# A change to a kernel

A Trainium2 kernel in raw Bass. Each change is traced through the code before it is run; then its result is given, and at the end why.

## The inputs

From the reference program:

~~~python
kernel_name = 'mk_gnn_ffn_d1_gnn_r8_c108a9'
~~~

The reference program's inputs, by name, type and shape:

~~~text
x: float32 [6250, 256]
src: int32 [206250]
dst: int32 [206250]
L0_gnn_W_heads: float32 [8, 64, 256]
L0_gnn_b_heads: float32 [8, 64]
L0_gnn_a_heads: float32 [8, 128]
L0_gnn_g_heads: float32 [8, 64]
L0_gnn_beta_heads: float32 [8, 64]
L0_gnn_W_out: float32 [256, 512]
L0_gnn_b_out: float32 [256]
L0_gnn_a_out: float32 [512]
L0_gnn_g_out: float32 [256]
L0_gnn_beta_out: float32 [256]
L0_ffn_router_w: float32 [8, 256]
L0_ffn_w1: float32 [8, 256, 256]
L0_ffn_b1: float32 [8, 256]
L0_ffn_w2: float32 [8, 256, 256]
L0_ffn_b2: float32 [8, 256]
~~~

## The kernel

This version passes the check below. Parts that the changes do not touch are left out, as marked.

~~~python
import concourse.bass as bass
from concourse import mybir
from contextlib import ExitStack
FP32 = mybir.dt.float32
BF16 = mybir.dt.bfloat16
FP16 = mybir.dt.float16
I32 = mybir.dt.int32
U16 = mybir.dt.uint16
U32 = mybir.dt.uint32
ALU = mybir.AluOpType
ACT = mybir.ActivationFunctionType
AX = mybir.AxisListType
P = 128
NODES = 6250
FEAT = 256
HEADS = 8
HDIM = 64
HD = HEADS * HDIM
# ... lines 19 to 23 left out
BLOCKS = NODES // NB
CHUNK_BLOCKS = 10
CHUNKS = BLOCKS // CHUNK_BLOCKS
assert CHUNKS * CHUNK_BLOCKS == BLOCKS and CHUNK_BLOCKS % 2 == 0 and BLOCKS % 2 == 0 and BLOCKS <= 64
EP = max(p for p in range(1, P + 1) if EDGES % p == 0)
ECOLS = EDGES // EP
EVEN = 112
assert EVEN % 16 == 0 and EVEN < min(NB, EP)
PARTS = 6
PCOLS = ECOLS // PARTS
assert PARTS * PCOLS == ECOLS
PART_TILES = (EP * PCOLS + 2 * (P - 1) * BLOCKS) // P
GROUP = 4
HALVES = 2
MOST_TILES = (EDGES + P * BLOCKS) // P
LANE_GROUPS = 2
STEPS = -(-MOST_TILES // (GROUP * LANE_GROUPS)) * GROUP * LANE_GROUPS
COLS = -(-STEPS // P) * P
GROUPS = STEPS // GROUP
LANE_RING = 2
LANE_CHUNKS = GROUPS // LANE_GROUPS
assert LANE_CHUNKS * LANE_GROUPS == GROUPS
PIECES = 3
DST_LOW = 1024
# ... lines 48 to 58 stand in the diff
assert LANE_CHUNKS % LANE_RING == 0
EXP_SET = "natural_log_exp_and_others"
ROW1 = HD + HEADS
ROW2 = FEAT + 4
class Chain:
    def __init__(self, eng, sem, base=0):
        self.eng, self.sem, self.base, self.n = eng, sem, base, 0
    def mark(self, ins):
        ins.then_inc(self.sem, 1)
        self.n += 1
    def wait(self):
        self.eng.wait_ge(self.sem, self.base + self.n)
def column(ap, width):
    return ap.unsqueeze(2).to_broadcast([ap.shape[0], ap.shape[1], width])
def middle(ap, count):
    return ap.unsqueeze(1).to_broadcast([ap.shape[0], count, ap.shape[1]])
class Beside:
# ... lines 76 to 78 left out
    def upto(self, step):
        while True:
            ready = [(d, n) for n, d in enumerate(self.due) if d is not None and (step is None or d <= step)]
# ... lines 82 to 85 left out
class Stage:
    def __init__(self, nc, ctx, sems, name):
        self.nc, self.ctx, self.sems, self.name = nc, ctx, sems, name
    def sb(self, name, shape, dt=FP32):
        return self.ctx.enter_context(self.nc.sbuf_tensor(f"{self.name}_{name}", shape, dt))
    def ps(self, name, shape, dt=FP32):
        return self.ctx.enter_context(self.nc.psum_tensor(f"{self.name}_{name}", shape, dt))
    def sem(self, name):
        return self.sems.enter_context(self.nc.semaphore(f"{self.name}_{name}"))
    def block(self):
        return self.ctx.enter_context(self.nc.Block())
def constants(nc, ctx, sems):
    st = Stage(nc, ctx, sems, "const")
    k = {
        "ident": st.sb("ident", [P, P]),
        "iota": st.sb("iota", [P, P]),
# ... lines 102 to 105 left out
    with ExitStack() as inner:
        block = inner.enter_context(nc.Block())
        @block.gpsimd
        def _(pool):
            nc.gpsimd.memset(k["ident"][:, :], 0.0).then_inc(zeroed, 1)
            nc.gpsimd.memset(k["eps"][:, :], LN_EPS)
            nc.gpsimd.iota(k["iota"][:, :], pattern=[[1, P]], base=0, channel_multiplier=0,
                           allow_small_or_imprecise_dtypes=True)
            nc.gpsimd.iota(k["iota_p"][:, :], pattern=[[0, 1]], base=0, channel_multiplier=1,
# ... lines 115 to 119 left out
def project_heads(nc, ctx, sems, k, x, w_heads, b_heads, a_heads, table1, s_src1, banks, spare):
    st = Stage(nc, ctx, sems, "proj")
# ... lines 122 to 128 left out
    w_rows = st.sb("w_rows", [P, HD // P, FEAT])
    w_t = st.sb("w_t", [P, KF, HD])
    a_cols = st.sb("a_cols", [P, HD // P, OUT])
    wa = st.sb("wa", [P, KF, OUT])
    b_col = st.sb("b_col", [P, HD // P])
    b_wide = st.sb("b_wide", [P, HD // P, P])
# ... lines 135 to 138 left out
    wide_ps, small_ps, ps_t, ps_h, ps_s = banks
# ... lines 140 to 182 left out
        dve, seq = nc.vector, Chain(nc.vector, s["vec"])
# ... lines 184 to 206 left out
    def scalar():
# ... lines 208 to 213 left out
        act.dma_start(b_row[:, 0:HD], flat_b.partition_broadcast(P)).then_inc(s["b_loaded"], 16)
# ... lines 215 to 217 left out
        for odd in range(PER_COLUMN):
            at = slice(odd * HDIM, (odd + 1) * HDIM)
            for side in range(2):
                first = side * HEADS + odd
                act.dma_start(flat_a[at, first:first + (HD // P - 1) * (OUT + PER_COLUMN) + 1:OUT + PER_COLUMN],
# ... lines 223 to 233 left out
        act.activation(b_row[:, HD:ROW1], ps_t[:, HEADS:OUT], ACT.Copy).then_inc(s["wa_kept"], 1)
# ... lines 235 to 241 left out
        for when, (what, n) in sorted(steps(), key=lambda one: one[0]):
# ... lines 243 to 258 left out
            else:
# ... lines 260 to 264 left out
                act.activation(rows[0:NB, n % ROWS, 0:HD], ps_h[0:NB, :], ACT.Copy)
                act.activation(rows[0:NB, n % ROWS, HD:ROW1], ps_s[0:NB, HEADS:OUT], ACT.Copy)
                act.activation(s_src1[0:NB, n, :], ps_s[0:NB, 0:HEADS], ACT.Copy).then_inc(s["rows_kept"], 1)
    def tensor():
# ... lines 269 to 271 left out
        for f in range(KF):
            for q in range(HD // P):
# ... lines 274 to 276 left out
        for f in range(KF):
            for q in range(HD // P):
                pe.matmul(small_ps[:, f, 0:OUT], w_rows[:, q, f * P:(f + 1) * P], a_cols[:, q, :], start=q == 0, stop=q == HD // P - 1)
        pe.wait_ge(s["b_widened"], 1)
        for q in range(HD // P):
            ins = pe.matmul(ps_t[:, 0:OUT], b_wide[:, q, :], a_cols[:, q, :], start=q == 0, stop=q == HD // P - 1)
# ... lines 283 to 289 left out
        for when, (what, n) in sorted(steps(), key=lambda one: one[0]):
# ... lines 291 to 307 left out
            else:
                for f in range(KF):
                    ins = pe.matmul(ps_s[0:NB, 0:OUT], normed_t[:, n % 2, f, :], wa[:, f, :], start=f == 0, stop=f == KF - 1)
# ... lines 311 to 319 left out
def sort_edges(nc, sems, k, src, dst, node_of, local_of, step_info, first_row, lane_rows, projection):
    with ExitStack() as ctx:
        st = Stage(nc, ctx, sems, "sort")
# ... lines 323 to 328 left out
        place = st.sb("place", [EP, PARTS, 2, PCOLS])
        flat_place = place[:, :, :, :].rearrange("p a h t -> p (a h t)")
# ... lines 331 to 336 left out
        before = st.sb("before", [P, P])
# ... lines 338 to 375 left out
        assert COLS <= 2048 and 64 * (DST_LOW - 1) < 65536
# ... lines 377 to 379 left out
        assert PCOLS % COLUMNS == 0 and COLUMNS % SLOTS == 0
# ... lines 381 to 387 left out
        packed = st.sb("packed", [P, 2, PART_TILES], FP16)
        TB = -(-PART_TILES // P)
        packed_t = st.sb("packed_t", [P, PARTS, TB, 2, P], FP16)
        reached = st.sb("reached", [P, 2, PART_TILES])
        SWEEPS = PCOLS // COLUMNS
        EVACUATED, TURNED, TURNS_OUT = 1, 2, 4
        assert TURNS_OUT < SWEEPS and TB <= 4
        step_of = st.sb("step_of", [P, PARTS * TB])
        QUARTER = COLS // 4
        def later(row, rows, dt):
            at = member_all[:, row * 2 * COLS:(row + rows) * 2 * COLS]
            return at.bitcast(dt).rearrange("p (r s) -> p r s", r=rows)
        goes_to = later(0, 2, FP32)
        route = member_all[:, 0:2 * COLS].bitcast(FP16).rearrange("p (u s) -> p u s", u=2)
# ... lines 402 to 412 stand in the diff
                 "local_made local_turned lane_kept lanes_stored")
        s = {n: st.sem(n) for n in names.split()}
        ps_a, ps_b = st.ps("ps_a", [P, 2, 512]), st.ps("ps_b", [P, 2, 512])
        ps_c, ps_d = st.ps("ps_c", [P, 2, 512]), st.ps("ps_d", [P, 2, 512])
        ps_r = [ps_b, ps_c]
        works, kept = projection(ctx, (ps_b, ps_c, ps_a[:, 1, :], ps_a[:, 0, :], ps_d[:, 1, :]),
                                 member_all[:, X_AT:X_AT + 4 * CHUNK_BLOCKS * FEAT].bitcast(FP32))
        block = st.block()
        @block.sync
        def _(sp):
            for to, edge_ends, there in ((src_i, src, s["src_loaded"]), (dst_i, dst, s["dst_loaded"])):
                by_row = edge_ends.rearrange("(p t) -> p t", p=EP)
                for at in (slice(0, EVEN), slice(EVEN, EP)):
# ... lines 426 to 430 left out
        @block.gpsimd
        def _(pool):
# ... lines 433 to 444 left out
            nc.gpsimd.iota(count_tiles[:, :], pattern=[[1, COLS]], base=0, channel_multiplier=0, **exact)
            nc.gpsimd.iota(count_all_h[:, :], pattern=[[1, COLS]], base=0, channel_multiplier=0, **exact)
            nc.gpsimd.iota(lanes_h[:, :], pattern=[[1, P]], base=0, channel_multiplier=0, **exact)
# ... lines 448 to 473 left out
        @block.vector
        def _(dve):
# ... lines 476 to 481 left out
            seq.mark(nc.vector.tensor_scalar(high[:, :], high[:, :], MAGIC, None, ALU.add))
            seq.wait()
            seq.mark(nc.vector.tensor_scalar(key[:, :], high[:, :], -MAGIC, None, ALU.add))
            seq.wait()
            def take_targets():
                dve.wait_ge(s["dst_loaded"], 32)
                seq.mark(nc.vector.tensor_scalar(scratch_i[:, :], dst_i[:, :], 10, None, ALU.logical_shift_right))
                nc.vector.tensor_scalar(src_i[:, :], dst_i[:, :], DST_LOW - 1, None, ALU.bitwise_and).then_inc(s["dst_used"], 1)
                dve.wait_ge(s["shaped"], 1)
                nc.vector.tensor_copy(before_b[:, :], before[0:EP, :]).then_inc(s["cast"], 1)
            def numbers():
                yield ranked_at(0, 9)
                seq.mark(nc.vector.tensor_scalar(high[:, :], high[:, :], -MAGIC, -float(NB), ALU.add, ALU.mult))
                yield ranked_at(0, 15)
                seq.wait()
                seq.mark(nc.vector.scalar_tensor_tensor(high[:, :], low[:, :], float(P), high[:, :], ALU.add, ALU.add))
                yield ranked_at(0, 23)
                seq.wait()
                seq.mark(nc.vector.scalar_tensor_tensor(high[:, :], scratch_i[:, :], float(P), high[:, :], ALU.mult, ALU.add))
# ... lines 501 to 506 left out
            for part in range(PARTS):
# ... lines 508 to 511 left out
                for b in range(BLOCKS):
                    nc.vector.tensor_scalar(member[:, b * PCOLS:(b + 1) * PCOLS], key[:, cols], float(b), None, ALU.is_equal)\
# ... lines 514 to 519 left out
                seq.mark(nc.vector.tensor_scalar(left_i[:, :], done_i[:, :], P - 1, None, ALU.bitwise_and))
# ... lines 521 to 528 left out
                seq.mark(nc.vector.scalar_tensor_tensor(count_i[:, :], upto[:, PCOLS - 1:PCOLS], float(P - 1), first_edge[:, :],
# ... lines 530 to 538 left out
                seq.mark(nc.vector.scalar_tensor_tensor(first_edge[:, :], first_tile[:, part:part + 1], float(P), first_edge[:, :],
# ... lines 540 to 543 left out
                seq.mark(nc.vector.tensor_scalar(total[:, :], upto[:, :], 1.0 / 512, MAGIC, ALU.mult, ALU.add))
                seq.wait()
                seq.mark(nc.vector.tensor_scalar(start[0:BLOCKS, :], total[0:BLOCKS, :], -MAGIC, 512.0, ALU.add, ALU.mult))
# ... lines 547 to 551 left out
                for pair in range(PAIRS):
# ... lines 553 to 556 left out
                    nc.vector.copy_predicated(place[:, part, :, :], both.bitcast(U16), ps_r[turn % RANKS][0:EP, :, 0:PCOLS])\
# ... lines 558 to 560 left out
            seq.mark(nc.vector.tensor_scalar(count_i[:, :], done[:, :], float(P - 1), None, ALU.add))
# ... lines 562 to 569 left out
            seq.mark(nc.vector.scalar_tensor_tensor(size_key[:, :], tiles_all[:, :], float(P), k["iota_p"][:, :], ALU.mult, ALU.add))
# ... lines 571 to 574 left out
            seq.mark(nc.vector.tensor_tensor(place_i[:, :].rearrange("p (a t) -> p a t", t=PCOLS), place[:, :, 0, :], place[:, :, 1, :],
# ... lines 576 to 579 left out
            seq.mark(nc.vector.tensor_scalar(scratch_i[:, :], place_i[:, :], P - 1, None, ALU.bitwise_and))
# ... lines 581 to 585 left out
            nc.vector.tensor_scalar(at_rank[:, :], k["iota"][:, 0:BLOCKS], rank_of[:, :], None, ALU.is_equal).then_inc(s["is_compared"], 1)
# ... lines 587 to 598 left out
            nc.vector.tensor_scalar(first_row[:, :], ps_a[0:1, 1, 0:BLOCKS], float(NB), None, ALU.mult)
            nc.vector.tensor_copy(tile[:, :], place_i[:, :]).then_inc(s["lane_known"], 1)
            dve.wait_ge(s["lane_known"], 2)
            def place_steps(part):
                dve.wait_ge(s["step_known"], part + 1)
                for t in range(TB):
                    n = part * TB + t
                    w = min(P, PART_TILES - t * P)
                    seq.mark(nc.vector.tensor_scalar(step_of[0:w, n:n + 1], ps_d[0:w, part % 2, t:t + 1], k["iota_p"][0:w, :],
                                                     float(t * P), ALU.add, ALU.add))
# ... lines 609 to 614 left out
                    if slot not in SCALED:
                        nc.vector.tensor_scalar(by_lane[:, slot, 0, :], lanes_h[:, :], lane[:, value_at], low[:, value_at],
                                                ALU.is_equal, ALU.mult)
                        nc.vector.tensor_scalar(by_lane[:, slot, 1, :], lanes_h[:, :], lane[:, value_at], high[:, value_at],
                                                ALU.is_equal, ALU.mult)
                    nc.vector.tensor_scalar(by_tile[:, slot, :], count_tiles_h[:, :], tile[:, value_at], None, ALU.is_equal)\
                        .then_inc(s["slot_made"], 1)
                if part:
                    place_steps(part - 1)
            place_steps(PARTS - 1)
            seq.wait()
            blocks = block_row[:, 1:STEPS + 1]
            last, here = flags[:, 0, 0:STEPS], flags[:, 1, 0:STEPS]
            def by_group(row):
# ... lines 629 to 662 stand in the diff
                seq.mark(nc.vector.tensor_tensor(place, spread, nowhere, ALU.add))
                yield
                firsts, nexts = by_group(blocks)[:, :, 0], by_group(block_row[:, 1 + GROUP:STEPS + 1])[:, :, 0]
                ended, taken_to = flags[:, 0, 0:GROUPS], flags[:, 0, GROUPS:2 * GROUPS]
                seq.mark(nc.vector.tensor_tensor(ended[:, 0:GROUPS - 1], firsts[:, 0:GROUPS - 1], nexts, ALU.not_equal))
# ... lines 668 to 677 stand in the diff
            for n in range(PARTS * TB):
                w = min(P, PART_TILES - n % TB * P)
                if n >= 2:
                    dve.wait_ge(s["route_used"], n - 1)
                nc.vector.tensor_scalar(route[0:w, n % 2, :], count_all_h[0:w, :], step_of[0:w, n:n + 1], None,
                                        ALU.is_equal).then_inc(s["route_made"], 1)
                if n >= 1:
                    next(numbers_of_banks, None)
                if n % 4 == 3:
                    next(numbers_of_banks, None)
            dve.wait_ge(s["route_used"], PARTS * TB)
            for _ in numbers_of_banks:
                pass
            for half, ps in enumerate((ps_a, ps_b)):
                seq.mark(nc.vector.tensor_scalar(final_i[:, 2 * half * QUARTER:2 * (half + 1) * QUARTER].rearrange("p (q t) -> p q t", q=2),
                                                 ps[:, :, 0:QUARTER], 16.0, k["iota_p"][:, :], ALU.mult, ALU.max))
            seq.wait()
            seq.mark(nc.vector.tensor_scalar(part_i[:, :], final_i[:, :], 17, None, ALU.logical_shift_right))
            seq.mark(nc.vector.tensor_scalar(part2_i[:, :], final_i[:, :], 10, P - 1, ALU.logical_shift_right, ALU.bitwise_and))
            seq.wait()
            seq.mark(nc.vector.tensor_scalar(count_tiles[:, :], part_i[:, :], 0.0, NO_NODE, ALU.is_equal, ALU.mult))
            seq.wait()
            nc.vector.tensor_tensor(local_of[:, :], count_tiles[:, :], part2_i[:, :], ALU.add).then_inc(s["local_made"], 1)
            seq.mark(nc.vector.tensor_scalar(final_i[:, :], final_i[:, :], DST_LOW - 1, None, ALU.bitwise_and))
            dve.wait_ge(s["local_made"], 1)
            seq.mark(nc.vector.tensor_scalar(count_tiles[:, :], part_i[:, :], -1.0, 0.0, ALU.add, ALU.max))
            seq.wait()
            seq.mark(nc.vector.scalar_tensor_tensor(node_of[:, :], count_tiles[:, :], float(DST_LOW), final_i[:, :],
                                                    ALU.mult, ALU.add))
            seq.wait()
        @block.scalar
        def _(act):
            nc.scalar.activation(block_row[:, :], k["iota"][0:1, 0:1].to_broadcast([1, STEPS + 2]), ACT.Copy, bias=-1.0)\
# ... lines 711 to 722 left out
            for q in range(4):
                of_step = (ps_c, ps_d)[q // 2][:, q % 2, 0:QUARTER]
                at, n = q * QUARTER, min(QUARTER, STEPS - q * QUARTER)
# ... lines 726 to 759 left out
            for q, ps in enumerate((ps_c[:, 0, :], ps_c[:, 1, :], ps_d[:, 0, :], ps_d[:, 1, :])):
                n = min(4, COLS // P - 4 * q)
                nc.scalar.activation(lane_t[:, 4 * q:4 * q + n, :], ps[:, 0:n * P].rearrange("p (n l) -> p n l", l=P), ACT.Copy)\
                    .then_inc(s["lane_kept"], 1)
        @block.tensor
        def _(pe):
# ... lines 766 to 822 left out
            def sweep_columns(part, first, last):
                for n in range(part * PCOLS + first * COLUMNS, part * PCOLS + last * COLUMNS):
# ... lines 825 to 828 left out
                    for number, ps in enumerate((ps_a, ps_b)):
                        ins = nc.tensor.matmul(ps[:, part % 2, 0:PART_TILES], by_lane[:, slot, number, :], by_tile[:, slot, :],
# ... lines 831 to 852 left out
            for part in range(PARTS):
                if part >= 2:
                    pe.wait_ge(s["packed_made"], part - 1)
                both_numbers = [ps[:, part % 2, 0:PART_TILES] for ps in (ps_a, ps_b)]
                for ps in both_numbers:
                    nc.tensor.matmul(ps, zeros_h[:, 0:P], zeros_h[:, :], start=True, stop=False)
# ... lines 859 to 864 left out
                for ps in both_numbers:
                    ins = nc.tensor.matmul(ps, zeros_h[:, 0:P], zeros_h[:, :], start=False, stop=True)
# ... lines 867 to 881 left out
                                          local_of[:, t * P:(t + 1) * P], k["ident"][:, :])
            ins.then_inc(s["local_turned"], 1)
def takes_by(step):
    return min(step, ALONE * GROUP) + max(0, -(-step // GROUP) - ALONE)
def done_by(rank):
    return STEPS if rank == BLOCKS - 1 else MOST_TILES * (rank + 1) // BLOCKS
AHEAD = 2
LATE = 8
ADDED_LATE = 3
LATE_OUT = LATE + 2 * GROUP
EACH_TURN = {"zeroed": 1, "split": 4, "is_split": 1, "hot_made": GROUPS, "turn_made": GROUPS, "scored": GROUPS, "reduced": GROUPS,
             "added": GROUPS, "leaky": GROUPS, "is_weight": GROUPS, "brought": GROUPS, "ready": STEPS, "summed": STEPS, "taken": takes_by(STEPS)}
def aggregate_heads(nc, sems, k, s, gathered, lanes_in, table, s_src, node_of, local_of, step_info, lane_rows, sums_of, beside):
    with ExitStack() as ctx:
# ... lines 896 to 904 stand in the diff
        hot = st.sb("hot", [P, HOTS, GROUP, P])
        hot_t = st.sb("hot_t", [P, TURNS, GROUP * P], BF16)
        lanes = st.sb("lanes", [P, LANE_RING, LANE_GROUPS * GROUP * P], BF16)
        pieces = st.sb("pieces", [P, BLOCKS, PIECES, heads], BF16)
        rest = hot[:, :, :, :].rearrange("p u j l -> p (u j l)")[:, 0:2 * BLOCKS * heads]\
            .rearrange("p (n b h) -> p n b h", b=BLOCKS, h=heads)
        score = st.sb("score", [P, 3, GROUP, heads])
# ... lines 912 to 918 stand in the diff
        EACH = PIECES * heads
        SCORES_BEHIND = 1
        emptied = st.sem("emptied")
        works = beside(ctx, s["taken"], s["is_split"])
        block = st.block()
        @block.sync
        def _(sp):
            extra = Beside(*(work() for work in works["sync"]))
            for n in range(LANE_CHUNKS):
                extra.upto((n - LANE_RING - 1) * LANE_GROUPS * GROUP)
                if n >= LANE_RING:
                    sp.wait_ge(s["turn_made"], (n - LANE_RING + 1) * LANE_GROUPS)
                first, count = n * LANE_GROUPS * GROUP, LANE_GROUPS * GROUP
# ... lines 932 to 934 left out
            extra.upto(None)
        @block.gpsimd
        def _(pool):
            for g in range(GROUPS):
                for j in range(GROUP):
                    step = g * GROUP + j
                    if g >= RING and j % 2 == 0:
                        pool.wait_ge(s["summed"], (g - RING) * GROUP + j + 2)
                    nc.gpsimd.indirect_dma_start(
                        out=rows[:, g % RING, j, :], out_offset=None, in_=table[:, :],
                        in_offset=bass.IndirectOffsetOnAxis(ap=node_of[:, step:step + 1], axis=0)).then_inc(gathered[g % RING], 16)
        def take_info(g, engine):
            _, (bank, place) = nc.values_load_multi_w_load_instructions(
# ... lines 948 to 960 stand in the diff
        def _(dve):
            seq = Chain(dve, s["split"])
            extra = Beside(*(work() for work in works["vector"]))
            def make_turn(g):
                n, part = g // LANE_GROUPS, g % LANE_GROUPS
                dve.wait_ge(lanes_in[n % LANE_RING], 16 * (n // LANE_RING + 1))
                if g >= TURNS:
                    dve.wait_ge(s["scored"], g - TURNS + 1)
                nc.vector.tensor_scalar(hot_t[:, g % TURNS, :],
                                        lanes[:, n % LANE_RING, part * GROUP * P:(part + 1) * GROUP * P],
                                        k["iota_p"][:, :], None, ALU.is_equal).then_inc(s["turn_made"], 1)
            def make_hot(g):
                if g >= HOTS:
                    dve.wait_ge(s["summed"], (g - HOTS + 1) * GROUP)
                nc.vector.tensor_tensor(hot[:, g % HOTS, :, :], middle(iota[:, :], GROUP),
                                        column(local_of[:, g * GROUP:(g + 1) * GROUP], P), ALU.is_equal)\
                    .then_inc(s["hot_made"], 1)
# ... lines 978 to 984 stand in the diff
                dve.wait_ge(s["reduced"], g + 1)
                nc.vector.tensor_tensor(score[:, g % 3, :, :], score[:, g % 3, :, :],
                                        rows[:, g % RING, :, width:width + heads], ALU.add).then_inc(s["added"], 1)
            def make_leaky(g):
                dve.wait_ge(s["added"], g + 1)
                flat = score[:, g % 3, :, :].rearrange("p j h -> p (j h)")
                nc.vector.scalar_tensor_tensor(flat, flat, SLOPE, flat, ALU.mult, ALU.max).then_inc(s["leaky"], 1)
            def weigh(g, j):
                by_head = rows[:, g % RING, j, 0:width].rearrange("p (h d) -> p h d", h=heads)
                nc.vector.tensor_tensor(by_head, by_head, column(near[:, g % 2, j, :], width // heads), ALU.mult)\
                    .then_inc(s["ready"], 1)
            nc.vector.memset(zeros[:, :], 0.0).then_inc(s["zeroed"], 1)
            nc.vector.tensor_copy(iota[:, :], k["iota"][:, :])
# ... lines 998 to 1007 left out
            for g in range(TURN_AHEAD):
                make_turn(g)
                if g < AHEAD:
                    make_hot(g)
                if 1 <= g <= AHEAD:
# ... lines 1013 to 1015 left out
            for g in range(GROUPS):
                dve.wait_ge(s["is_weight"], g + 1)
                nc.vector.tensor_copy(near[:, g % 2, :, :], weight[:, g % 3, :, :]).then_inc(s["brought"], 1)
                if g + AHEAD < GROUPS:
                    reduce_pieces(g + AHEAD)
                dve.wait_ge(s["brought"], g + 1)
                weigh(g, 0)
                if g + AHEAD < GROUPS:
                    add_target(g + AHEAD)
                extra.upto(g * GROUP)
                weigh(g, 1)
                if g + AHEAD < GROUPS:
                    make_leaky(g + AHEAD)
# ... lines 1029 to 1034 left out
                if g + AHEAD < GROUPS:
                    make_hot(g + AHEAD)
                extra.upto(g * GROUP + 3)
            extra.upto(None)
        @block.scalar
        def _(act):
# ... lines 1041 to 1044 left out
            def take(bank, place, summed, takes):
                here = banks[:, bass.ds(bank, width)]
                act.wait_ge(s["summed"], summed)
                if takes:
                    act.wait_ge(emptied, takes)
                nc.scalar.activation(sums_of[:, bass.ds(place * width, width)], here, ACT.Copy).then_inc(s["taken"], 1)
                act.wait_ge(s["taken"], takes + 1)
                nc.scalar.activation(here, k["iota"][:, 0:1].to_broadcast([P, width]), ACT.Copy, scale=0.0).then_inc(emptied, 1)
            extra = Beside(*(work() for work in works["scalar"]))
            act.preload_act_table_set(EXP_SET)
            for g in range(AHEAD):
                make_weight(g)
            for g in range(ALONE):
                info = flush_info(g, mybir.EngineType.Activation)
                for j in range(GROUP):
                    step = g * GROUP + j
                    take(info[j], info[GROUP + j], step + 1, step)
                    if j == 1:
                        make_weight(g + AHEAD)
                    extra.upto(step)
            for g in range(ALONE, GROUPS):
                if g + AHEAD < GROUPS:
                    make_weight(g + AHEAD)
                for j in range(GROUP - 1):
                    extra.upto(g * GROUP + j)
                bank, place = take_info(g, mybir.EngineType.Activation)
                take(bank, place, (g + 1) * GROUP, takes_by(g * GROUP))
                extra.upto(g * GROUP + GROUP - 1)
            extra.upto(None)
        @block.tensor
        def _(pe):
            pe.wait_ge(s["zeroed"], 1)
            for b in range(SUM_BANKS):
                for q in range(4):
                    nc.tensor.matmul(banks[:, b * 512 + q * P:b * 512 + (q + 1) * P], zeros[:, :], zeros[:, :], start=True, stop=True)
            pe.wait_ge(s["is_split"], 1)
            blocks = {}
            def source_scores(g):
                if g % IDS == 0:
                    first, count = g * GROUP, min(IDS, GROUPS - g) * GROUP
                    _, found = nc.values_load_multi_w_load_instructions(
                        step_info[0:1, first:first + count], engines=(mybir.EngineType.PE,), min_val=0, max_val=BLOCKS - 1,
# ... lines 1087 to 1098 stand in the diff
                _, found = nc.values_load_multi_w_load_instructions(
                    step_info[64:65, first:first + count], engines=(mybir.EngineType.PE,), min_val=0,
                    max_val=(SUM_BANKS - 1) * 512, skip_runtime_bounds_check_because="the sort writes them within bounds")
                return found
            extra = Beside(*(work() for work in works["tensor"]))
            for g in range(SCORE_AHEAD):
                source_scores(g)
            for g in range(GROUPS):
                info = bank_info(g * 2 * GROUP, GROUP)
                if g >= ALONE:
                    pe.wait_ge(emptied, takes_by((g if g < ALONE + BACK + 1 else g - BACK + 1) * GROUP))
# ... lines 1110 to 1117 stand in the diff
                    if j == SCORES_BEHIND and g + SCORE_AHEAD < GROUPS:
                        source_scores(g + SCORE_AHEAD)
                    extra.upto(step)
            extra.upto(None)
def aggregate_out(nc, sems, k, s, gathered, lanes_in, table, s_src, node_of, local_of, step_info, lane_rows, sums_of, beside, loads):
    with ExitStack() as ctx:
        st = Stage(nc, ctx, sems, "out")
        RING, HOTS, TURNS, BANKS = OUT_RING, 6, 10, 3
        BATCH, LEAD = 4, 6
        BATCHES = GROUPS // BATCH
        assert BATCHES * BATCH == GROUPS
        TURN_AHEAD = LEAD + BATCH
        rows = st.sb("rows", [P, RING, GROUP, ROW2])
        hot = st.sb("hot", [P, HOTS, GROUP, P])
        hot_t = st.sb("hot_t", [P, TURNS, GROUP * P], BF16)
        lanes = st.sb("lanes", [P, LANE_RING, LANE_GROUPS * GROUP * P], BF16)
        pieces = st.sb("pieces", [P, BLOCKS, PIECES], BF16)
# ... lines 1135 to 1138 left out
        banks = st.ps("banks", [P, BANKS, HALVES, FEAT])
        ps_s = st.ps("ps_s", [P, 512])
# ... lines 1141 to 1145 left out
        block = st.block()
        def block_ids(engine, first_group):
            first, count = first_group * GROUP, min(BATCH, GROUPS - first_group) * GROUP
            _, found = nc.values_load_multi_w_load_instructions(
                step_info[96:97, first:first + count], engines=(engine,), min_val=0, max_val=BLOCKS - 1,
                skip_runtime_bounds_check_because="the sort writes them within bounds")
            return [nc.s_assert_within(v, 0, BLOCKS - 1, skip_runtime_bounds_check_because="a block") for v in found]
        @block.sync
# ... lines 1154 to 1168 left out
        @block.gpsimd
        def _(pool):
            for g in range(GROUPS):
                for j in range(GROUP):
                    step = g * GROUP + j
                    if g >= RING and j % HALVES == 0:
                        pool.wait_ge(s["summed"], base["summed"] + (g - RING) * GROUP + j + HALVES)
                    nc.gpsimd.indirect_dma_start(
                        out=rows[:, g % RING, j, :], out_offset=None, in_=table[:, :],
                        in_offset=bass.IndirectOffsetOnAxis(ap=node_of[:, step:step + 1], axis=0)).then_inc(gathered[g % RING], 16)
        @block.vector
        def _(dve):
# ... lines 1181 to 1183 left out
            def make_turn(g):
                n, part = g // LANE_GROUPS, g % LANE_GROUPS
                dve.wait_ge(lanes_in[n % LANE_RING], lanes_base + 16 * (n // LANE_RING + 1))
                if g >= TURNS:
                    dve.wait_ge(s["scored"], base["scored"] + (g - TURNS) // BATCH + 1)
                nc.vector.tensor_scalar(hot_t[:, g % TURNS, :],
                                        lanes[:, n % LANE_RING, part * GROUP * P:(part + 1) * GROUP * P],
                                        k["iota_p"][:, :], None, ALU.is_equal).then_inc(s["turn_made"], 1)
            def reduce_pieces(batch):
                dve.wait_ge(s["scored"], base["scored"] + batch + 1)
                nc.vector.tensor_reduce(picked[:, batch % 2, :],
                                        ps_s[:, 0:BATCH * GROUP * PIECES].rearrange("p (j c) -> p j c", c=PIECES),
                                        AX.X, ALU.add).then_inc(s["reduced"], 1)
            def add_target(g):
                dve.wait_ge(gathered[g % RING], gathered_base[g % RING] + (g // RING + 1) * 16 * GROUP)
                dve.wait_ge(s["reduced"], base["reduced"] + g // BATCH + 1)
# ... lines 1200 to 1205 left out
            def weigh(g, j):
                step = g * GROUP + j
                nc.vector.tensor_scalar(hot[:, g % HOTS, j, :], k["iota"][:, :], local_of[:, step:step + 1],
                                        weight[:, g % 3, j:j + 1], ALU.is_equal, ALU.mult).then_inc(s["ready"], 1)
            def add_bank(run):
                for step in range(run * HALVES, (run + 1) * HALVES):
                    if step % (BATCH * GROUP) == 0:
                        places["now"] = block_ids(mybir.EngineType.DVE, step // GROUP)
                    place = places["now"][step % (BATCH * GROUP)]
                    if step % HALVES == 0:
                        dve.wait_ge(s["summed"], base["summed"] + (run + 1) * HALVES)
                    if step:
                        dve.wait_ge(s["taken"], base["taken"] + step)
                    here = sums_of[:, bass.ds(place * FEAT, FEAT)]
                    nc.vector.tensor_tensor(here, banks[:, run % BANKS, step % HALVES, :], here, ALU.add).then_inc(s["taken"], 1)
# ... lines 1221 to 1233 left out
            for g in range(AHEAD):
# ... lines 1235 to 1237 left out
            for g in range(GROUPS + 2):
                if g < GROUPS:
                    dve.wait_ge(s["is_weight"], base["is_weight"] + g + 1)
                    if g >= HOTS:
                        dve.wait_ge(s["summed"], base["summed"] + (g - HOTS + 1) * GROUP)
                    weigh(g, 0)
                if (g + AHEAD + 1) % BATCH == 0 and g + AHEAD + 1 < GROUPS:
                    reduce_pieces((g + AHEAD + 1) // BATCH)
# ... lines 1246 to 1248 left out
                if g + AHEAD < GROUPS:
                    add_target(g + AHEAD)
                if ADDED_LATE <= g * HALVES < STEPS // HALVES + ADDED_LATE:
# ... lines 1252 to 1255 left out
                if g + AHEAD < GROUPS:
                    make_leaky(g + AHEAD)
# ... lines 1258 to 1262 left out
                if ADDED_LATE <= g * HALVES + 1 < STEPS // HALVES + ADDED_LATE:
# ... lines 1264 to 1266 left out
        @block.scalar
        def _(act):
# ... lines 1269 to 1273 left out
            for g in range(AHEAD):
                make_weight(g)
            for g in range(GROUPS):
                extra.upto(g * GROUP)
                if g + AHEAD < GROUPS:
                    make_weight(g + AHEAD)
                extra.upto(g * GROUP + GROUP - 1)
            extra.upto(None)
        @block.tensor
        def _(pe):
            def source_scores(batch):
                blocks = block_ids(mybir.EngineType.PE, batch * BATCH)
                pe.wait_ge(s["turn_made"], base["turn_made"] + (batch + 1) * BATCH)
                if batch:
                    pe.wait_ge(s["reduced"], base["reduced"] + batch)
                flat = pieces[:, :, :].rearrange("p b c -> p (b c)")
                for n in range(BATCH * GROUP):
                    turn = (batch * BATCH + n // GROUP) % TURNS
                    ins = nc.tensor.matmul(ps_s[:, n * PIECES:(n + 1) * PIECES], hot_t[:, turn, n % GROUP * P:(n % GROUP + 1) * P],
                                           flat[:, bass.ds(blocks[n] * PIECES, PIECES)], start=True, stop=True)
# ... lines 1294 to 1298 left out
            for g in range(GROUPS):
                for j in range(GROUP):
                    step, run = g * GROUP + j, (g * GROUP + j) // HALVES
                    if step % HALVES == 0 and run >= BANKS:
                        pe.wait_ge(s["taken"], base["taken"] + (run - BANKS + 1) * HALVES)
                    pe.wait_ge(s["ready"], base["ready"] + step + 1)
                    nc.tensor.matmul(banks[:, run % BANKS, step % HALVES, :], hot[:, g % HOTS, j, :], rows[:, g % RING, j, 0:FEAT],
# ... lines 1306 to 1308 left out
                    extra.upto(step)
            extra.upto(None)
def project_out(nc, ctx, sems, k, taken, src_split, s_src1, sums1, g_heads, beta_heads, w_out, b_out, a_out, first_row, table2, s_src2):
    st = Stage(nc, ctx, sems, "mid")
    OUT = FEAT + 2
    RQ, KQ = FEAT // P, HD // P
    FRONT = KQ * NB
    SHARES = 4
    work = st.sb("work", [P, RQ, HD])
# ... lines 1318 to 1328 left out
    ps_t, ps_h = st.ps("ps_t", [P, 512]), st.ps("ps_h", [P, 512])
# ... lines 1330 to 1334 left out
    def sync():
# ... lines 1336 to 1349 left out
        for rank in range(BLOCKS):
            yield done_by(rank) + LATE + 32
            sp.wait_ge(s["rows_made"], rank + 1)
            _, (first,) = nc.values_load_multi_w_load_instructions(
                first_row[:, rank:rank + 1], engines=(mybir.EngineType.SP,), min_val=0, max_val=NODES - NB,
                skip_runtime_bounds_check_because="the sort writes them within bounds")
            for at in (slice(0, EVEN), slice(EVEN, NB)):
                sp.dma_start(table2[bass.ds(first + at.start, at.stop - at.start), :], rows[at, :]).then_inc(s["stored"], 16)
        yield STEPS + LATE + 44
        sp.wait_ge(s["stored"], 32 * BLOCKS)
    def vector():
        dve, seq = nc.vector, Chain(nc.vector, s["vec"])
# ... lines 1362 to 1378 left out
        for rank in range(BLOCKS):
# ... lines 1380 to 1382 left out
            for h in range(HEADS):
                seq.mark(dve.bn_stats(stats[:, h, :], sums1[0:NB, rank * HD + h * HDIM:rank * HD + (h + 1) * HDIM]))
# ... lines 1385 to 1419 left out
    def scalar():
        act, seq = nc.scalar, Chain(nc.scalar, s["act_seq"])
# ... lines 1422 to 1430 left out
        for rank in range(BLOCKS):
# ... lines 1432 to 1439 left out
            for part in range(SHARES):
# ... lines 1441 to 1444 left out
                for h in range(part * HEADS // SHARES, (part + 1) * HEADS // SHARES):
                    ins = act.activation(normed[:, h * HDIM:(h + 1) * HDIM], sums1[0:NB, rank * HD + h * HDIM:rank * HD + (h + 1) * HDIM],
# ... lines 1447 to 1505 left out
def experts(nc, ctx, sems, k, taken, loaded, weights_loaded, s_src1, sums2, x, g_out, beta_out, router_w, w1_sb, b1, w2_sb, b2, first_row, out):
    st = Stage(nc, ctx, sems, "moe")
# ... lines 1508 to 1523 left out
        st.sb(n, [NB, 1]) for n in ("root_1", "root_2", "newton", "scale_1", "scale_2", "more", "less"))
# ... lines 1525 to 1530 left out
    ps_h = st.ps("ps_h", [P, 2, 512])
    ps_y, ps_x = st.ps("ps_y", [P, 512]), st.ps("ps_x", [P, 512])
# ... lines 1533 to 1536 left out
    names = ("loaded b_loaded vec act_seq vec_body var_1 is_root_1 is_given is_power is_first var_2 is_root_2 is_base is_token turned "
             "turn_kept logits reduced is_prob combined combine_turned combine_kept router_turned router_kept hidden_made hidden_kept "
# ... lines 1539 to 1547 left out
    def first_node(rank):
        _, (node,) = nc.values_load_multi_w_load_instructions(
            first_row[:, rank:rank + 1], engines=(mybir.EngineType.SP,), min_val=0, max_val=NODES - NB,
            skip_runtime_bounds_check_because="the sort writes them within bounds")
# ... lines 1552 to 1587 left out
    def front_vector():
        dve, seq = nc.vector, Chain(nc.vector, s["vec"])
# ... lines 1590 to 1598 left out
        for rank in range(BLOCKS):
# ... lines 1600 to 1646 left out
            dve.tensor_tensor(probs[:, :, :], logits_ps, column(share[:, :], EXPERTS), ALU.subtract).then_inc(s["reduced"], 1)
# ... lines 1648 to 1668 left out
            for n in range(2):
                seq.mark(dve.tensor_tensor(pick[:, n, :, :], middle(k["iota"][0:NB, 0:EXPERTS], 2),
# ... lines 1671 to 1698 left out
    def front_scalar():
        act, seq = nc.scalar, Chain(nc.scalar, s["act_seq"])
# ... lines 1701 to 1703 left out
        for rank in range(BLOCKS):
# ... lines 1705 to 1723 left out
            act.wait_ge(s["reduced"], pair + 1)
# ... lines 1725 to 1820 left out
def build(nc, t):
    with ExitStack() as ctx, ExitStack() as sems:
# ... lines 1823 to 1825 left out
        node_of = shared.sb("node_of", [P, COLS], I32)
        local_of = shared.sb("local_of", [P, COLS])
        step_info = shared.sb("step_info", [P, GROUPS * 2 * GROUP], I32)
        first_row = shared.sb("first_row", [1, BLOCKS], I32)
        s_src2 = shared.sb("s_src2", [P, BLOCKS])
        table1 = nc.dram_tensor("table1", [NODES, ROW1], FP32, kind="Internal").ap()
        table2 = nc.dram_tensor("table2", [NODES, ROW2], FP32, kind="Internal").ap()
        lane_rows = nc.dram_tensor("lane_rows", [COLS, P], BF16, kind="Internal").ap()
        gnn = {n: t["L0_gnn_" + n] for n in ("W_heads b_heads a_heads g_heads beta_heads W_out b_out a_out g_out beta_out").split()}
        ffn = {n: t["L0_ffn_" + n] for n in "router_w w1 b1 w2 b2".split()}
        def projection(inner, banks, spare):
            return project_heads(nc, inner, sems, k, t["x"], gnn["W_heads"], gnn["b_heads"], gnn["a_heads"], table1, s_src1, banks, spare)
        sort_edges(nc, sems, k, t["src"], t["dst"], node_of, local_of, step_info, first_row, lane_rows, projection)
        agg = {n: shared.sem("agg_" + n) for n in EACH_TURN}
# ... lines 1840 to 1846 stand in the diff
            aggregate_heads(nc, sems, k, agg, gathered, lanes_in, table1, s_src1, node_of, local_of, step_info, lane_rows, sums1, project)
        late = Stage(nc, ctx, sems, "late")
        sums2 = late.sb("sums2", [P, BLOCKS * FEAT])
        w1_sb = late.sb("w1", [P, FEAT // P, EXPERTS, FEAT])
        w2_sb = late.sb("w2", [P, FEAT // P, EXPERTS, FEAT])
        loads = [(sb[:, q, :, :], w[:, q * P:(q + 1) * P, :].rearrange("e p f -> p e f"))
                 for sb, w in ((w1_sb, ffn["w1"]), (w2_sb, ffn["w2"])) for q in range(FEAT // P)]
        def mix(inner, taken, loaded, count):
            return experts(nc, inner, sems, k, taken, loaded, count, s_src1, sums2, t["x"], gnn["g_out"], gnn["beta_out"], ffn["router_w"],
                           w1_sb, ffn["b1"], w2_sb, ffn["b2"], first_row, t["out"])
        aggregate_out(nc, sems, k, agg, gathered, lanes_in, table2, s_src2, node_of, local_of, step_info, lane_rows, sums2, mix, loads)
def kernel(**inputs):
    import numpy as np
    import concourse.bacc as bacc
# ... lines 1861 to 1869 left out
~~~

## The check

Each version is built for the chip and then run in the instruction-level simulator with its race detector on. The run must end, and the outputs must be finite and agree with the reference within bounds. A version can fail by a data race, a semaphore race, a deadlock, NaN or inf, wrong values, a read of memory that it has not written, or a refusal by the build. The simulator fills memory that was never written with NaN and refuses most reads of bytes that still belong to an earlier tile.

## Change 1, to the kernel above

~~~diff
--- before.py
+++ after.py
@@ -48,11 +48,10 @@
 MAGIC = 1.5 * 2.0 ** 23
 TILE_SHIFT = P.bit_length() - 1
 assert 1 << TILE_SHIFT == P
-SUM_BANKS = 4
-assert SUM_BANKS & (SUM_BANKS - 1) == 0
-NOWHERES = 2
+SUM_BANKS = 3
+NOWHERES = 1
 ALONE = -(-3 * BLOCKS // GROUP)
-BACK = 3
+BACK = 2
 NOWHERE = 100000.0
 NO_NODE = 1000.0
 HEADS_RING, OUT_RING = 6, 9
@@ -402,11 +401,12 @@
         final_i, part_i, part2_i = (later(r, 1, I32)[:, 0, :] for r in (2, 3, 4))
         flags = later(5, 2, FP32)[0:1, :, :]
         assert GROUP % NOWHERES == 0
-        nowhere = k["iota"][0:1, BLOCKS:BLOCKS + NOWHERES].unsqueeze(1).unsqueeze(1)\
+        nowhere = k["iota"][0:1, BLOCKS - NOWHERES:BLOCKS].unsqueeze(1).unsqueeze(1)\
             .to_broadcast([1, GROUPS, GROUP // NOWHERES, NOWHERES])
         lane_t = st.sb("lane_t", [P, COLS // P, P], BF16)
         block_row = st.sb("block_row", [1, STEPS + 2])
-        turn_i, before_i = part_i[0:1, 0:STEPS], part2_i[0:1, 0:STEPS]
+        before_i = part2_i[0:1, 0:STEPS]
+        third = later(1, 2, FP32)[0:1, :, 0:STEPS]
         names = ("src_loaded dst_loaded zeroed shaped vec is_member counted totals_out placed_start ranked rank_used prefixed "
                  "numbered lane_made scaled slot_made slot_used swept packed_made packed_turned turn_out reach_made step_made "
                  "step_known route_made route_used block_known row_ready laid_out dst_used cast lane_known is_keyed is_spread is_compared picked "
@@ -629,34 +629,37 @@
                 return row.rearrange("p (g j) -> p g j", j=GROUP)
             def numbers_of(row):
                 return step_info[row:row + 1, :].rearrange("p (g k j) -> p g k j", k=2, j=GROUP)
-            def bank_of(info, block):
-                return nc.vector.tensor_scalar(info, by_group(block), SUM_BANKS - 1, 9, ALU.bitwise_and, ALU.logical_shift_left)
             def bank_numbers():
                 dve.wait_ge(s["block_known"], 4)
                 seq.mark(nc.vector.tensor_copy(step_info[96:97, 0:STEPS], blocks))
                 yield
                 seq.mark(nc.vector.tensor_tensor(last, blocks, block_row[:, 2:STEPS + 2], ALU.not_equal))
                 yield
-                seq.mark(nc.vector.tensor_copy(turn_i, blocks))
-                yield
                 seq.wait()
                 seq.mark(nc.vector.scalar_tensor_tensor(before_i, blocks, -1.0, last, ALU.add, ALU.add))
                 yield
-                seq.mark(bank_of(numbers_of(64)[:, :, 0, :], turn_i))
-                yield
-                seq.wait()
-                seq.mark(bank_of(numbers_of(32)[:, :, 0, :], before_i))
-                yield
-                seq.mark(nc.vector.tensor_scalar(turn_i, blocks, 1.0, None, ALU.add))
-                yield
+                seq.wait()
+                for row, of in enumerate((blocks, before_i)):
+                    seq.mark(nc.vector.tensor_scalar(third[:, row, :], of, 1.0 / SUM_BANKS, MAGIC, ALU.mult, ALU.add))
+                    yield
+                seq.wait()
+                for row in range(2):
+                    seq.mark(nc.vector.tensor_scalar(third[:, row, :], third[:, row, :], -MAGIC, -float(SUM_BANKS), ALU.add, ALU.mult))
+                    yield
+                seq.wait()
+                for row, of in enumerate((blocks, before_i)):
+                    seq.mark(nc.vector.scalar_tensor_tensor(third[:, row, :], of, 1.0, third[:, row, :], ALU.add, ALU.add))
+                    yield
+                seq.wait()
+                for row, kept_at in ((0, 64), (1, 32)):
+                    seq.mark(nc.vector.tensor_scalar(numbers_of(kept_at)[:, :, 0, :], by_group(third[:, row, :]), 512.0, None, ALU.mult))
+                    yield
                 spread = here.rearrange("p (g a b) -> p g a b", a=GROUP // NOWHERES, b=NOWHERES)
                 place = numbers_of(32)[:, :, 1, :].rearrange("p g (a b) -> p g a b", b=NOWHERES)
                 seq.mark(nc.vector.tensor_tensor(spread, blocks.rearrange("p (g a b) -> p g a b", a=GROUP // NOWHERES, b=NOWHERES),
                                                  nowhere, ALU.subtract))
                 yield
                 seq.wait()
-                seq.mark(bank_of(numbers_of(64)[:, :, 1, :], turn_i))
-                yield
                 seq.mark(nc.vector.tensor_tensor(here, here, last, ALU.mult))
                 yield
                 seq.wait()
@@ -668,10 +671,10 @@
                 seq.mark(nc.vector.memset(ended[:, GROUPS - 1:GROUPS], 1.0))
                 yield
                 seq.wait()
-                seq.mark(nc.vector.scalar_tensor_tensor(taken_to, firsts, -float(BLOCKS), ended, ALU.add, ALU.mult))
+                seq.mark(nc.vector.scalar_tensor_tensor(taken_to, firsts, 1.0 - BLOCKS, ended, ALU.add, ALU.mult))
                 yield
                 seq.wait()
-                seq.mark(nc.vector.tensor_scalar(numbers_of(32)[:, ALONE:GROUPS, 1, 0], taken_to[:, ALONE:GROUPS], float(BLOCKS), None,
+                seq.mark(nc.vector.tensor_scalar(numbers_of(32)[:, ALONE:GROUPS, 1, 0], taken_to[:, ALONE:GROUPS], BLOCKS - 1.0, None,
                                                  ALU.add))
             numbers_of_banks = bank_numbers()
             dve.wait_ge(s["step_made"], 1)
@@ -896,9 +899,9 @@
         st = Stage(nc, ctx, sems, "heads")
         row, width, heads = ROW1, HD, HEADS
         RING = HEADS_RING
-        HOTS = 3
-        TURNS = 3
-        SCORE_AHEAD = AHEAD + 1
+        HOTS = 4
+        TURNS = 4
+        SCORE_AHEAD = AHEAD + 2
         TURN_AHEAD = SCORE_AHEAD + 1
         IDS = 4
         rows = st.sb("rows", [P, RING, GROUP, row])
@@ -912,7 +915,7 @@
         weight = st.sb("weight", [P, 3, GROUP, heads])
         zeros = st.sb("zeros", [P, P], BF16)
         banks = st.ps("banks", [P, SUM_BANKS * 512])
-        ps_s = st.ps("ps_s", [P, 512])
+        ps_s = st.ps("ps_s", [P, 2, 512])
         ps_k = st.ps("ps_k", [P, 512])
         near = ps_k[:, 0:2 * GROUP * heads].rearrange("p (u j h) -> p u j h", u=2, h=heads)
         iota = ps_k[:, 512 - P:512]
@@ -948,13 +951,13 @@
                 step_info[32:33, g * 2 * GROUP + GROUP - 1:g * 2 * GROUP + GROUP + 1], engines=(engine,), min_val=0,
                 max_val=SUM_BANKS * 512, skip_runtime_bounds_check_because="the sort writes them within bounds")
             return (nc.s_assert_within(bank, 0, (SUM_BANKS - 1) * 512, skip_runtime_bounds_check_because="a bank"),
-                    nc.s_assert_within(place, 0, BLOCKS + NOWHERES - 1, skip_runtime_bounds_check_because="a block or none"))
+                    nc.s_assert_within(place, 0, BLOCKS - 1, skip_runtime_bounds_check_because="a block or none"))
         def flush_info(g, engine):
             _, found = nc.values_load_multi_w_load_instructions(
                 step_info[32:33, g * 2 * GROUP:(g + 1) * 2 * GROUP], engines=(engine,), min_val=0,
                 max_val=SUM_BANKS * 512, skip_runtime_bounds_check_because="the sort writes them within bounds")
             bank = [nc.s_assert_within(v, 0, (SUM_BANKS - 1) * 512, skip_runtime_bounds_check_because="a bank") for v in found[0:GROUP]]
-            place = [nc.s_assert_within(v, 0, BLOCKS + NOWHERES - 1, skip_runtime_bounds_check_because="a block or none")
+            place = [nc.s_assert_within(v, 0, BLOCKS - 1, skip_runtime_bounds_check_because="a block or none")
                      for v in found[GROUP:2 * GROUP]]
             return bank + place
         @block.vector
@@ -978,7 +981,7 @@
             def reduce_pieces(g):
                 dve.wait_ge(s["scored"], g + 1)
                 nc.vector.tensor_reduce(score[:, g % 3, :, :],
-                                        ps_s[:, 0:GROUP * EACH].rearrange("p (j c h) -> p j h c", c=PIECES, h=heads),
+                                        ps_s[:, g % 2, 0:GROUP * EACH].rearrange("p (j c h) -> p j h c", c=PIECES, h=heads),
                                         AX.X, ALU.add).then_inc(s["reduced"], 1)
             def add_target(g):
                 dve.wait_ge(gathered[g % RING], (g // RING + 1) * 16 * GROUP)
@@ -1087,12 +1090,12 @@
                         skip_runtime_bounds_check_because="the sort writes them within bounds")
                     blocks["now"] = [nc.s_assert_within(v, 0, BLOCKS - 1, skip_runtime_bounds_check_because="a block") for v in found]
                 pe.wait_ge(s["turn_made"], g + 1)
-                if g:
-                    pe.wait_ge(s["reduced"], g)
+                if g >= 2:
+                    pe.wait_ge(s["reduced"], g - 1)
                 flat = pieces[:, :, :, :].rearrange("p b c h -> p (b c h)")
                 for j in range(GROUP):
                     of = blocks["now"][g % IDS * GROUP + j]
-                    ins = nc.tensor.matmul(ps_s[:, j * EACH:(j + 1) * EACH], hot_t[:, g % TURNS, j * P:(j + 1) * P],
+                    ins = nc.tensor.matmul(ps_s[:, g % 2, j * EACH:(j + 1) * EACH], hot_t[:, g % TURNS, j * P:(j + 1) * P],
                                            flat[:, bass.ds(of * EACH, EACH)], start=True, stop=True)
                 ins.then_inc(s["scored"], 1)
             def bank_info(first, count):
@@ -1110,8 +1113,8 @@
                 pe.wait_ge(s["hot_made"], g + 1)
                 for j in range(GROUP):
                     step = g * GROUP + j
-                    if g < ALONE and step >= SUM_BANKS - 1:
-                        pe.wait_ge(emptied, step - SUM_BANKS + 2)
+                    if g < ALONE and step >= SUM_BANKS:
+                        pe.wait_ge(emptied, step - SUM_BANKS + 1)
                     pe.wait_ge(s["ready"], step + 1)
                     nc.tensor.matmul(banks[:, bass.ds(info[j], width)], hot[:, g % HOTS, j, :], rows[:, g % RING, j, 0:width],
                                      start=False, stop=True, skip_group_check=True).then_inc(s["summed"], 1)
@@ -1840,7 +1843,7 @@
         gathered = [shared.sem(f"gathered{u}") for u in range(max(HEADS_RING, OUT_RING))]
         lanes_in = [shared.sem(f"lanes_in{u}") for u in range(LANE_RING)]
         with ExitStack() as heads:
-            sums1 = heads.enter_context(nc.sbuf_tensor("sums1", [P, (BLOCKS + NOWHERES) * HD], FP32))
+            sums1 = heads.enter_context(nc.sbuf_tensor("sums1", [P, BLOCKS * HD], FP32))
             def project(inner, taken, src_split):
                 return project_out(nc, inner, sems, k, taken, src_split, s_src1, sums1, gnn["g_heads"], gnn["beta_heads"], gnn["W_out"], gnn["b_out"],
                                    gnn["a_out"], first_row, table2, s_src2)
~~~

### Trace

1. Hunks in order.
 - Constants: `SUM_BANKS` 4→3, `NOWHERES` 2→1, `BACK` 3→2.
 - Sort views: `nowhere` is now `iota[BLOCKS-1:BLOCKS]`, `turn_i` is gone, and `third = later(1, 2, FP32)` is new.
 - `bank_numbers`: bit-and/shift becomes a rounding modulo 3. The row 64, k=1 numbers are no longer written.
 - `taken_to`: offset BLOCKS → BLOCKS-1.
 - Heads: `HOTS`, `TURNS` 3→4, `SCORE_AHEAD` 3→4, so `TURN_AHEAD` 4→5.
 - `ps_s` becomes two banks, indexed `g % 2` in the reduce and the matmul. The wait on `reduced` goes from g to g-1, from g=2 on.
 - Place asserts become BLOCKS-1.
 - The ALONE-phase `emptied` wait and the size of `sums1` change.

2. Space. PSUM in the heads stage: `banks` 3 + `ps_s` 2 + `ps_k` 1 = 6, with `ps_t` and `ps_h` making 8. It was 4+1+1+2 = 8, so it fits. SBUF: `hot` grows 4·128·4 = 2048 B, `hot_t` grows 512·2 = 1024 B, and `sums1` shrinks 2·512·4 = 4096 B. The net is 1024 B less.

3. Is the modulo right? x·(1/3)+MAGIC rounds to the nearest integer, since the spacing at 1.5·2^23 is 1. Then (v-MAGIC)·(-3), then x+1+that. x=0: 0 → 1. x=1: 0.33→0 → 2. x=2: 0.67→1 → 3-3=0. x=49: 16.33→16 → 50-48=2. x=-1: -0.33→0 → 0. So the bank is (x+1) mod 3, times 512 gives 0, 512 or 1024, inside `(SUM_BANKS - 1) * 512` = 1024. Thirds never tie.

4. Ordering in the generator. `last` is marked, then `seq.wait()`, then `before_i`, then `seq.wait()` before `third` reads it. Each of the three `third` passes is followed by `seq.wait()`. The updates are in place on identical elements. The inputs `blocks`, `before_i` and `third` all start on partition 0, so no two-input op mixes quadrants. The store to rows 64 and 32 has one input. `here` is still written, waited for and then multiplied by `last`.

5. Bytes under `third`: rows 1 and 2 of `member_all`. Row 2 is `final_i`, written only after `for _ in numbers_of_banks`; `third` was last read several waits earlier. Row 1 is the second half of `goes_to`, whose users are left out. The generator starts with `wait_ge(s["block_known"], 4)`, and the route loop, which overwrites the first half, sits after `wait_ge(s["step_made"], 1)`. `route` covers row 0 only, so `third` does not touch it. The printed lines show no later reader of row 1.

6. Does anything miss row 64, k=1? `bank_info(g * 2 * GROUP, GROUP)` loads four values, which are k=0 only. No printed reader of k=1 exists.

7. Junk takes now land in place 49, a real slot. Can they spoil block 49? A non-last take copies the bank of block-1, already emptied, so zeros go to slot 49. The real flush of block 49 is the final take: `ended[GROUPS-1]` is 1.0, firsts=49, so place = (49-49)·1+49, and the bank at j=3 is 49-1+1=49. `done_by(49)` is STEPS, so the reader comes after it. Zeros go first and data last. Within `take`, `wait_ge(s["taken"], takes + 1)` orders successive writes of the slot.

8. Three banks, ALONE phase. PE at step s≥3 waits for `emptied` ≥ s-2, so takes 0..s-3 are finished; the old s-4+2 was the same number. Takes s-2 and s-1 may be in flight.
 - Take s-1 touches block_s - 1 in either case, a different bank.
 - Take s-2 with b=block_{s-2} and last set touches b, while block_s is b+1 or b+2.
 - Take s-2 not last touches b-1, while block_s is b or b+1.
 All are distinct mod 3. The earlier owner of the bank, block_s - 3, ends by s-3 at the latest and is emptied. Step 2 with take 0 follows the same cases.

9. Group phase. ALONE = 38. At g=38 PE waits for 152; at 39, 153; at 40, 154. At g=41, `g - BACK + 1` = 40, `takes_by(160)` = 154: takes of groups ≤ g-2 are done and take g-1 may run. With b the first block of g-1: if it ended, the take touches b and PE writes b+1 or b+2. If not, it touches b-1 and PE writes b or b+1. They are again distinct. Block b+2 reuses the bank of b-1, which ended in group g-2 or earlier and is emptied. This needs at most one change per group, which is what the ALONE split provides with blocks in ascending size. The last group, with all of it block 49, has no change.

10. Accumulation after a ScalarE zero: the Trainium skill, in "PSUM — Partial Sum Buffer", says ScalarE writes leave the `has_written` bits alone and that 0 is the seed safe either way. The initial matmul loop still covers `range(SUM_BANKS)`.

11. `ps_s` halves. [P,2,512] fp32 puts each parity in its own 2 KiB bank. Score g needs `reduced` ≥ g-1, so reduce g-2, the last reader of that bank, is done. PE on g and DVE on g-1 use different banks, which is what the same page asks for.

12. Deadlock at the start? DVE makes turns 0..3, then turn 4 waits for `scored` ≥ 1. PE score 0 needs turn 0 only. Scores 2 and 3 need `reduced` 1 and 2. The prologue branch `1 <= g <= AHEAD` is partly left out, but it is where groups 0 and 1 are prepared, and nothing there needs scores 2 or 3.

13. Steady state. PE at (g, j=1) issues score g+4 needing `reduced` ≥ g+3. Reduce g+2 is issued in DVE iteration g before `weigh(g, 0)`, which PE has already waited for. It needs turn g+4, from iteration g-1. Turn g+5 waits for `scored` ≥ g+2, long met, and its slot (g+1)%4 was last read by score g+1. `make_hot(g+2)` waits for `summed` (g-1)·4, also met.

14. Sync chunks. Turn 2n is needed in DVE iteration 2n-5, step 8n-20; before loading chunk n sync runs `extra.upto` 8n-24. Could sync side work wait for vector work that DVE reaches only later? DVE has run side work through 8n-20. The margin shrank from 8 steps to 4, yet sync stores are due at done_by+LATE+32, an offset that looks late. The producers' due numbers are left out. Chunk 2 for turn 4 needs `turn_made` ≥ 2 and only side work due at -8.

15. Tighter `emptied` against ACT: take g-2 comes after `make_weight(g)`, which needs leaky(g) from DVE iteration g-2 and score g from PE group g-4. No cycle is found.

16. Weighing. The riskiest new access is the reuse of one of three banks while a take is in flight, closed by `wait_ge(emptied, ...)` with the mod-3 cases. The second is junk in slot 49, closed by the final real take. What remains uncertain is the unseen reader of `goes_to` and the side-work due times. The version is expected to pass.

Verdict before the run: it passes the check (chance of passing: 80 in 100).

### Result

The version passed the check. It also gave the right result on a Trainium2 chip.

## Why change 1 passed

A near version failed with a data race:

~~~text
RaceCondition: Single-core race (core 0)
READ(sort_member) without proper synchronization with prior op WRITE(sort_member) which is DVE instruction #3677, but this READ is only synchronized with DVE instructions through #3675.
Prior Instruction I-8137 : DVE TensorScalarPtr wait:S[sort_vec]>=137 out=[dt.int32@sort_member_set+6656:[[12000, 1], [1, 1664]]] in=[dt.float32@sort_block_row_set+1:[[1666, 1], [1, 1664]], -1, dt.float32@sort_member_set+8320:[[12000, 1], [1, 1664]]] op0=AluOpType.add reverse0=False op1=AluOpType.add reverse1=False apply_transpose=False is_tensor_scalar_addr=False is_scalar_tensor_tensor=True is_tensor_tensor_scan=False negate_second_output=False  update:S[sort_vec]++1
[cut]
~~~

From that version to this one:

~~~diff
--- before.py
+++ after.py
@@ -639,4 +639,5 @@
                 seq.mark(nc.vector.scalar_tensor_tensor(before_i, blocks, -1.0, last, ALU.add, ALU.add))
                 yield
+                seq.wait()
                 for row, of in enumerate((blocks, before_i)):
                     seq.mark(nc.vector.tensor_scalar(third[:, row, :], of, 1.0 / SUM_BANKS, MAGIC, ALU.mult, ALU.add))
~~~

The place most easily broken is the new chain in `bank_numbers`. `before_i` is written by `scalar_tensor_tensor(before_i, blocks, -1.0, last, ALU.add, ALU.add)`, and the row 1 trip of the first `third` pass reads it on the same engine. The `seq.wait()` between them keeps it right: it waits on `sort_vec` for every mark so far, `before_i` included. The later passes have their own `seq.wait()`.

The near version lacks only that wait. Its message names the unsynchronized write: int32 at `sort_member_set+6656`, which is 4·1664, row 4 of `later`, so `part2_i` and `before_i`. Its second input, at +8320 = 5·1664, is `last`. The write is #3677 and the read is covered only through #3675. The reader is cut off; likely it is `tensor_scalar(third[:, 1, :], before_i, ...)`.

Before the change, the `bank_of` of row 64 stood after the write, then a `seq.wait()`, and only then did a `bank_of` read `before_i`.

The rule is the Trainium skill's, under "VectorE: DVE Perf Modes": the per-op DRAIN does not make a Vector read after a Vector write safe, and a semaphore between them does. That page also says one intervening Vector instruction removed the staleness it measured, and the row 0 trip intervenes here. Harm from the near version on a chip is therefore unclear, and not run.

The trace in hindsight. Step 4 decided it: "then `seq.wait()` before `third` reads it" is exactly the line the near version lacks. Step 16 ranked the three-bank reuse as riskiest; the near run tested the wait instead.

Recounted: 8 PSUM banks, 1024 B less SBUF, `emptied` thresholds 152, 153, 154, 154 for groups 38 to 41, and `scored` ≥ g+2 for turn g+5.

Step 5 (other users of `goes_to`), step 9 (one block change per group, ascending sizes), steps 12 and 13 (parts of the prologue and of the DVE loop) and step 14 (side-work due times) rested on left-out lines. The pass settles the deadlock doubt of step 14 and, for these inputs, the doubts of steps 5 and 9.

To carry over. When a same-engine computation is rewritten and an instruction that stood between a Vector write and its reader goes away, look for a semaphore wait after that write's mark and before the first new read of those bytes, even when the read is only the second trip of a small loop.
